# Double-buffered high and low parts of the rotated q and k, fewer stacking DMAs on one completion semaphore, and reordered Pool staging in the attention phase

A Trainium2 kernel in raw Bass, reviewed for correctness before it was run.

## The reference

~~~python
import numpy as np
import jax
import jax.numpy as jnp
def _softmax(x, axis=-1):
    return jax.nn.softmax(x, axis=axis)
def _gelu(x):
    return jax.nn.gelu(x, approximate=True)
def _silu(x):
    return jax.nn.silu(x)
def _sigmoid(x):
    return jax.nn.sigmoid(x)
def _layernorm(x, axis=-1, eps=1e-05):
    m = jnp.mean(x, axis=axis, keepdims=True)
    v = jnp.var(x, axis=axis, keepdims=True)
    return (x - m) / jnp.sqrt(v + eps)
def _scatter_add(tgt, idx, src, axis=0):
    return tgt.at[idx].add(src)
def _segment_sum(src, seg, n):
    return jax.ops.segment_sum(src, seg, n)
kernel_name = 'mk_seq_postln_d1_jaxref_r8_bbc902'
def setup_inputs(seed: int=0):
    np.random.seed(seed)
    _w = jnp.asarray
    def _L0_attn_setup():
        import jax, jax.numpy as jnp
        import numpy as np
        B, N, D = (4, 256, 128)
        H, HD = (16, 64)
        MAX_SEQ = 512
        INNER = H * HD
        def _rope_tables(n, head_dim):
            inv_freq = 1.0 / 10000.0 ** (jnp.arange(0, head_dim, 2, dtype=jnp.float32) / head_dim)
            pos = jnp.arange(n, dtype=jnp.float32)
            ang = pos[:, None] * inv_freq[None, :]
            return (jnp.sin(ang), jnp.cos(ang))
        key = jax.random.key(seed)
        ks = jax.random.split(key, 5)
        s = 0.02
        return {'x': jax.random.normal(ks[0], (B, N, D), dtype=jnp.float32), 'ln_gamma': jnp.ones((D,), jnp.float32), 'ln_beta': jnp.zeros((D,), jnp.float32), 'w_qkv': jax.random.normal(ks[1], (D, 3 * INNER), dtype=jnp.float32) * s, 'w_out': jax.random.normal(ks[2], (INNER, D), dtype=jnp.float32) * s, 'b_out': jnp.zeros((D,), jnp.float32)}
    _L0_attn_in = _L0_attn_setup()
    def _L0_ffn_setup():
        import jax, jax.numpy as jnp
        import numpy as np
        TOPK = 4
        key = jax.random.key(seed)
        ks = jax.random.split(key, 9)
        B, T, D = (4, 256, 128)
        E, H = (32, 128)
        HS = H * TOPK
        s = lambda k, shape, fan: jax.random.normal(k, shape, dtype=jnp.float32) / np.sqrt(fan)
        return {'x': jax.random.normal(ks[0], (B, T, D), dtype=jnp.float32), 'router_w': s(ks[1], (E, D), D), 'router_bias': jnp.zeros((E,), dtype=jnp.float32), 'gate_w': s(ks[2], (E, H, D), D), 'up_w': s(ks[3], (E, H, D), D), 'down_w': s(ks[4], (E, D, H), H), 'sgate_w': s(ks[5], (HS, D), D), 'sup_w': s(ks[6], (HS, D), D), 'sdown_w': s(ks[7], (D, HS), HS)}
    _L0_ffn_in = _L0_ffn_setup()
    _d = {'L0_attn_x': _L0_attn_in['x'], 'L0_attn_ln_gamma': _L0_attn_in['ln_gamma'], 'L0_attn_ln_beta': _L0_attn_in['ln_beta'], 'L0_attn_w_qkv': _L0_attn_in['w_qkv'], 'L0_attn_w_out': _L0_attn_in['w_out'], 'L0_attn_b_out': _L0_attn_in['b_out'], 'L0_ffn_router_w': _L0_ffn_in['router_w'], 'L0_ffn_router_bias': _L0_ffn_in['router_bias'], 'L0_ffn_gate_w': _L0_ffn_in['gate_w'], 'L0_ffn_up_w': _L0_ffn_in['up_w'], 'L0_ffn_down_w': _L0_ffn_in['down_w'], 'L0_ffn_sgate_w': _L0_ffn_in['sgate_w'], 'L0_ffn_sup_w': _L0_ffn_in['sup_w'], 'L0_ffn_sdown_w': _L0_ffn_in['sdown_w']}
    _x0 = _d['L0_attn_x']
    _d['L0_attn_x'] = jax.random.normal(jax.random.fold_in(jax.random.key(seed), 1), (4, 512, 128), dtype=_x0.dtype)
    del _x0
    return _d
def reference(L0_attn_x, L0_attn_ln_gamma, L0_attn_ln_beta, L0_attn_w_qkv, L0_attn_w_out, L0_attn_b_out, L0_ffn_router_w, L0_ffn_router_bias, L0_ffn_gate_w, L0_ffn_up_w, L0_ffn_down_w, L0_ffn_sgate_w, L0_ffn_sup_w, L0_ffn_sdown_w):
    def _L0_attn_ref(x, ln_gamma, ln_beta, w_qkv, w_out, b_out):
        import jax, jax.numpy as jnp
        import numpy as np
        B, N, D = (4, 256, 128)
        H, HD = (16, 64)
        MAX_SEQ = 512
        INNER = H * HD
        def _rope_tables(n, head_dim):
            inv_freq = 1.0 / 10000.0 ** (jnp.arange(0, head_dim, 2, dtype=jnp.float32) / head_dim)
            pos = jnp.arange(n, dtype=jnp.float32)
            ang = pos[:, None] * inv_freq[None, :]
            return (jnp.sin(ang), jnp.cos(ang))
        b, n, d = x.shape
        mu = jnp.mean(x, axis=-1, keepdims=True)
        var = jnp.var(x, axis=-1, keepdims=True)
        xn = (x - mu) / jnp.sqrt(var + 1e-05) * ln_gamma + ln_beta
        qkv = xn @ w_qkv
        q, k, v = jnp.split(qkv, 3, axis=-1)
        def to_heads(t):
            return t.reshape(b, n, H, HD).transpose(0, 2, 1, 3)
        q, k, v = (to_heads(q), to_heads(k), to_heads(v))
        sin, cos = _rope_tables(n, HD)
        sin = sin[None, None]
        cos = cos[None, None]
        half = HD // 2
        def rotate(t):
            t1, t2 = (t[..., :half], t[..., half:])
            return jnp.concatenate([t1 * cos - t2 * sin, t2 * cos + t1 * sin], axis=-1)
        qr, kr = (rotate(q), rotate(k))
        scale = HD ** (-0.5)
        scores = jnp.einsum('bhid,bhjd->bhij', qr, kr) * scale
        probs = jax.nn.softmax(scores, axis=-1)
        out = jnp.einsum('bhij,bhjd->bhid', probs, v)
        out = out.transpose(0, 2, 1, 3).reshape(b, n, INNER)
        return out @ w_out + b_out
    def _L0_ffn_ref(x, router_w, router_bias, gate_w, up_w, down_w, sgate_w, sup_w, sdown_w):
        import jax, jax.numpy as jnp
        import numpy as np
        TOPK = 4
        B, T, D = x.shape
        flat = x.reshape(B * T, D)
        logits = flat.astype(jnp.float32) @ router_w.T + router_bias
        scores = jax.nn.softmax(logits, axis=-1)
        topk_scores, topk_idx = jax.lax.top_k(scores, TOPK)
        topk_scores = topk_scores / jnp.clip(topk_scores.sum(axis=-1, keepdims=True), 1e-12, None)
        h = jax.nn.silu(jnp.einsum('nd,ehd->neh', flat, gate_w)) * jnp.einsum('nd,ehd->neh', flat, up_w)
        expert_out = jnp.einsum('neh,edh->ned', h, down_w)
        sel = jnp.take_along_axis(expert_out, topk_idx[:, :, None], axis=1)
        out = (sel * topk_scores.astype(flat.dtype)[:, :, None]).sum(axis=1)
        out = out + jax.nn.silu(flat @ sgate_w.T) * (flat @ sup_w.T) @ sdown_w.T
        return out.reshape(B, T, D)
    x = L0_attn_x
    x = _layernorm(x + _L0_attn_ref(x, L0_attn_ln_gamma, L0_attn_ln_beta, L0_attn_w_qkv, L0_attn_w_out, L0_attn_b_out), axis=-1)
    x = _layernorm(x + _L0_ffn_ref(x, L0_ffn_router_w, L0_ffn_router_bias, L0_ffn_gate_w, L0_ffn_up_w, L0_ffn_down_w, L0_ffn_sgate_w, L0_ffn_sup_w, L0_ffn_sdown_w), axis=-1)
    return x
_drawn_inputs = setup_inputs
def setup_inputs(seed=0):
    import zlib
    import numpy as np
    out = dict(_drawn_inputs(seed))
    spreads = {'L0_attn_ln_gamma': (1.0, 0.2),
     'L0_attn_ln_beta': (0.0, 0.1),
     'L0_attn_b_out': (0.0, 0.1),
     'L0_ffn_router_bias': (0.0, 0.1)}
    factors = {}
    for name, (base, spread) in spreads.items():
        noise = np.random.default_rng([zlib.crc32(name.encode()), seed]).standard_normal(out[name].shape)
        drawn = base * np.exp(spread * noise) if base else spread * noise
        out[name] = jnp.asarray(drawn.astype(out[name].dtype))
    for name, factor in factors.items():
        out[name] = (out[name] * factor).astype(out[name].dtype)
    return out
~~~

## The kernel before

This version passed the check below.

Parts that the change does not touch are left out, as marked.

~~~python
from contextlib import ExitStack
import numpy as np
import concourse.bass as bass
from concourse import mybir
F32 = mybir.dt.float32
F32R = mybir.dt.float32r
ALU = mybir.AluOpType
ACT = mybir.ActivationFunctionType
AX_X = mybir.AxisListType.X
P = 128
BATCH, SEQ, D = 4, 512, 128
HEADS, HEAD_DIM = 16, 64
TILES = SEQ // P
PAIRS = HEADS // 2
HEAD_SLOTS = BATCH * HEADS
EXPERTS, HIDDEN, TOP_K = 32, 128, 4
SHARED = 4
BLOCKS = EXPERTS + SHARED
ITEMS = BLOCKS * BATCH
EPS = 1e-5
HALF = HEAD_DIM // 2
def positive(eng, sem, value):
# ... lines 23 to 35 left out
def layer_program(nc, x, gamma, beta, wqkv, wout, bout, rope, router_w, router_b, ffn_w, out):
    with ExitStack() as ctx:
        def sb(name, shape, dt=F32):
            return ctx.enter_context(nc.sbuf_tensor(name, shape, dt))
        def sem(name):
            return ctx.enter_context(nc.semaphore(name))
        psum = ctx.enter_context(nc.psum_tensor("psum", [P, 8, 512], F32))
        ident = sb("ident", [P, P])
        gamma_c = sb("gamma_c", [P, 1])
        beta_c = sb("beta_c", [P, 1])
        eps_c = sb("eps_c", [P, 1])
        ones_c = sb("ones_c", [P, 1])
        bout_row = sb("bout_row", [P, D])
        rbias_row = sb("rbias_row", [P, EXPERTS])
        router_sb = sb("router_sb", [D, EXPERTS])
        rope_sb = sb("rope_sb", [P, 2, 2, SEQ])
        x_tok = sb("x_tok", [P, BATCH * TILES, D])
        normed_tok = sb("normed_tok", [P, BATCH * TILES, D])
        stats = sb("stats", [P, BATCH * TILES, 6])
        mean_var = sb("mean_var", [P, BATCH * TILES, 2])
        std = sb("std", [P, BATCH * TILES, 1])
        xT = sb("xT", [P, BATCH, SEQ])
        xT_hi = sb("xT_hi", [P, BATCH, SEQ], F32R)
        xT_lo = sb("xT_lo", [P, BATCH, SEQ], F32R)
        wqkv_raw = sb("wqkv_raw", [P, 3, P])
        wqkv_hi = sb("wqkv_hi", [P, 3, P], F32R)
        wqkv_lo = sb("wqkv_lo", [P, 3, P], F32R)
        wout_sb = sb("wout_sb", [P, PAIRS, 2, D])
        qk_flat = sb("qk_flat", [P, 2, SEQ])
        qk_swap = sb("qk_swap", [P, 2, SEQ])
        qk_hi = sb("qk_hi", [P, 2, SEQ], F32R)
        qk_lo = sb("qk_lo", [P, 2, SEQ], F32R)
        stacks = sb("stacks", [P, 2, 2, 3, SEQ], F32R)
        v_flat = sb("v_flat", [P, SEQ])
        v_parts = sb("v_parts", [P, 4, 2, TILES, P], F32R)
        neg_max = sb("neg_max", [P, 4, TILES])
        row_sum = sb("row_sum", [P, 4, TILES])
        inv_sum = sb("inv_sum", [P, 4, TILES])
        probs = sb("probs", [P, 4, TILES, SEQ])
        probsT_hi = sb("probsT_hi", [P, TILES, SEQ], F32R)
        probsT_lo = sb("probsT_lo", [P, TILES, SEQ], F32R)
        headT = sb("headT", [P, 2, SEQ])
        logits = sb("logits", [P, 16, EXPERTS])
        row_stat = sb("row_stat", [P, 4, 16])
        SENT = EXPERTS + 4
        scores_r = sb("scores_r", [P, 16, SENT])
        marked = sb("marked", [P, 16, SENT])
        top8 = sb("top8", [P, 16, 8])
        weights_tok = probs[:, 0, :, :].rearrange("p t (a e) -> p (t a) e", e=P)
        weightsT = sb("weightsT", [P, BATCH, SEQ], F32R)
        ffn_raw = sb("ffn_raw", [P, 2, 3, P])
        ffn_hi = sb("ffn_hi", [P, 2, 3, P], F32R)
        ffn_lo = sb("ffn_lo", [P, 2, 3, P], F32R)
        pick = sb("pick", [P, BLOCKS])
        pick_wide = sb("pick_wide", [P, 2, P], F32R)
# ... lines 91 to 101 left out
        summed = sem("summed")
        stats_done = sem("stats_done")
        var_done = sem("var_done")
        std_done = sem("std_done")
        rstd_done = sem("rstd_done")
        normed = sem("normed")
        norm_turned = sem("norm_turned")
        xT_done = sem("xT_done")
        xT_hi_done = sem("xT_hi_done")
        xT_lo_done = sem("xT_lo_done")
        resid_done = sem("resid_done")
        out_done = sem("out_done")
        wqkv_in = sem("wqkv_in")
        wout_in = sem("wout_in")
        wq_staged = [sem(f"wqkv_staged{m}") for m in range(3)]
        wq_step = sem("wq_step")
        q_projected, k_projected, v_projected = sem("q_projected"), sem("k_projected"), sem("v_projected")
        q_flat_done, k_flat_done, v_flat_done = sem("q_flat_done"), sem("k_flat_done"), sem("v_flat_done")
        swapped = [sem("q_swapped"), sem("k_swapped")]
        rope_step = sem("rope_step")
        turned_by = [sem("q_turned_by"), sem("k_turned_by")]
        qk_hi_done = [sem("q_hi_done"), sem("k_hi_done")]
        rotated = [sem("q_rotated"), sem("k_rotated")]
        stacked = [sem("q_stacked"), sem("k_stacked")]
        v_turned = sem("v_turned")
        v_hi_done, v_lo_done = sem("v_hi_done"), sem("v_lo_done")
        scored = sem("scored")
        maxed = sem("maxed")
        exped = sem("exped")
        inverted = sem("inverted")
        probs_turned = sem("probs_turned")
        probsT_hi_done, probsT_lo_done = sem("probsT_hi_done"), sem("probsT_lo_done")
        mixed = sem("mixed")
        headT_done = sem("headT_done")
        head_projected = sem("head_projected")
        y_added = sem("y_added")
        r_logits = sem("r_logits")
        r_step = sem("r_step")
        r_exp = sem("r_exp")
        r_sent = sem("r_sent")
        weights_done = sem("weights_done")
        weights_turned = sem("weights_turned")
        weightsT_copied = sem("weightsT_copied")
        weightsT_done = sem("weightsT_done")
        pick_step = sem("pick_step")
        ffn_in = [sem("ffn_in0"), sem("ffn_in1")]
        ffn_step = sem("ffn_step")
# ... lines 149 to 158 left out
        CONSTS = 16 * 7
        block = ctx.enter_context(nc.Block())
        def tiles_of(b):
            return slice(TILES * b, TILES * (b + 1))
        @block.sync
        def _(sp):
            for b in range(BATCH):
                sp.dma_start(x_tok[:, tiles_of(b), :], x_dram[:, b, :, :]).then_inc(x_in[b], 16)
                if b == 0:
                    sp.dma_start(wqkv_raw[:], wqkv[:, 0, :, :]).then_inc(wqkv_in, 16)
                    sp.dma_start(wout_sb[:], wout).then_inc(wout_in, 16)
            sp.dma_start(gamma_c[:], gamma).then_inc(consts_in, 16)
            sp.dma_start(beta_c[:], beta).then_inc(consts_in, 16)
            sp.dma_start(rope_sb[:], rope).then_inc(consts_in, 16)
            sp.dma_start(bout_row[:], bout).then_inc(consts_in, 16)
            sp.dma_start(rbias_row[:], router_b).then_inc(consts_in, 16)
            sp.dma_start(router_sb[:], router_w).then_inc(consts_in, 16)
            sp.dma_start(ffn_raw[:], ffn_w[:, 0:2, :, :]).then_inc(consts_in, 16)
            def value(v):
                if not isinstance(v, int):
                    sp.compute_val(v)
                return v
            def wait_all(*waits):
                for s, v in [(s, value(v)) for s, v in waits]:
                    positive(sp, s, v)
            def swap(m, done, w):
                wait_all((done, w + 1), (rotated[m], w))
                for piece in range(4):
                    src = HALF * piece
                    dst = HALF * (piece ^ 1)
                    sp.dma_start(qk_swap[dst:dst + HALF, m, :], qk_flat[src:src + HALF, m, :])\
                        .then_inc(swapped[m], 16)
            def stack(m, w, buf):
                wait_all((rotated[m], w + 1), (scored, 8 * w - 8))
                for s in range(2):
                    rows = slice(HEAD_DIM * s, HEAD_DIM * (s + 1))
                    top, low = slice(0, HEAD_DIM), slice(HEAD_DIM, P)
                    moves = [(stacks[top, buf, s, m, :], qk_hi), (stacks[low, buf, s, m, :], qk_lo)]
                    if m == 1:
                        moves += [(stacks[top, buf, s, 2, :], qk_lo), (stacks[low, buf, s, 2, :], qk_hi)]
                    for dst, src in moves:
                        sp.dma_start(dst.bitcast(F32), src[rows, m, :].bitcast(F32)).then_inc(stacked[m], 16)
            def slot(h, r, live):
                if r % 2 == 1 and live(5):
                    swap(0, q_flat_done, 4 * h + (r + 5) // 2)
                if r % 2 == 0 and live(4):
                    swap(1, k_flat_done, 4 * h + (r + 4) // 2)
                if r % 2 == 0 and live(2):
                    w, buf = 4 * h + (r + 2) // 2, (r + 2) // 2 % 2
                    stack(0, w, buf)
                    stack(1, w, buf)
                if r == 0 and live(8):
                    nxt = value(h + 1)
                    for m in range(3):
                        sp.wait_ge(wq_staged[m], nxt)
                    sp.dma_start(wqkv_raw[:], wqkv[:, bass.ds(nxt, 1), :, :].rearrange("p a m n -> p (a m) n"))\
                        .then_inc(wqkv_in, 16)
            run_slots(sp, slot, HEAD_SLOTS, 5, 4)
            for par in range(2):
                sp.wait_ge(ffn_staged, par + 1)
                sp.dma_start(ffn_raw[:, par, :, :], ffn_w[:, 2 + par, :, :]).then_inc(ffn_in[par], 16)
            with sp.Fori(1, BLOCKS // 2 - 1) as h:
                for par in range(2):
                    block_no, count = value(2 * h + (2 + par)), value(2 * h + (par + 1))
                    sp.wait_ge(ffn_staged, count)
                    sp.dma_start(ffn_raw[:, par, :, :],
                                 ffn_w[:, bass.ds(block_no, 1), :, :].rearrange("p a m n -> p (a m) n"))\
                        .then_inc(ffn_in[par], 16)
            for b in range(BATCH):
                sp.wait_ge(normed, 2 * BATCH + b + 1)
                sp.dma_start(out_dram[:, b, :, :], normed_tok[:, tiles_of(b), :]).then_inc(out_done, 16)
            sp.wait_ge(out_done, 16 * BATCH)
        @block.tensor
        def _(pe):
            def three(dst, w_hi, w_lo, m_hi, m_lo, start=True, stop=True):
                nc.tensor.matmul(dst, w_lo, m_hi, start=start, stop=False)
                nc.tensor.matmul(dst, w_hi, m_lo, start=False, stop=False)
                return nc.tensor.matmul(dst, w_hi, m_hi, start=False, stop=stop)
            def turn_normed(norm):
                for b in range(BATCH):
# ... lines 239 to 241 left out
                    mm.then_inc(norm_turned, 1)
            def turn_back(b):
                for i in range(TILES):
                    mm = nc.tensor.transpose(psum[:, 4 + b, i * P:(i + 1) * P], yT[:, b, i * P:(i + 1) * P], ident[:])
                mm.then_inc(back_turned, 1)
            pe.wait_ge(ident_step, 2)
            turn_normed(0)
            pe.wait_ge(xT_lo_done, BATCH)
            def slot(h, r, live):
                t = 8 * h + r
                for q in range(TILES):
                    c = 4 * t + q
                    if live(-2):
                        if q == 0:
                            pe.wait_ge(exped, 4 * (t - 1))
                        positive(pe, probsT_lo_done, c - 8 - 1)
                        for i in range(TILES):
                            mm = nc.tensor.transpose(psum[:, 2 + q % 2, i * P:(i + 1) * P],
                                                     probs[:, (r - 2) % 4, i, q * P:(q + 1) * P], ident[:])
                        mm.then_inc(probs_turned, 1)
                    if live(0):
                        if q == 0 and r % 2 == 0:
                            w = 4 * h + r // 2
                            pe.wait_ge(stacked[0], 64 * w + 64)
                            pe.wait_ge(stacked[1], 128 * w + 128)
                        positive(pe, exped, c - 1)
                        st = stacks[:, r // 2 % 2, r % 2]
                        lhs = st[:, 0, q * P:(q + 1) * P]
                        nc.tensor.matmul(psum[:, q % 2, :], lhs, st[:, 2, :], start=True, stop=False)
                        nc.tensor.matmul(psum[:, q % 2, :], lhs, st[:, 1, :], start=False, stop=True)\
                            .then_inc(scored, 1)
                    back = 2 if q >= 2 else 3
                    if live(-back):
                        j, rr = (q + 2) % 4, (r - back) % 8
                        pe.wait_ge(probsT_lo_done, c - 10 + 1)
                        if j == 0:
                            positive(pe, headT_done, t - back - 1)
                            pair = 4 * h + (r - back) // 2
                            pe.wait_ge(v_lo_done, pair + 1)
                        lhs = v_parts[:, rr // 2, rr % 2, j, :]
                        dst = psum[:, 4 + rr % 2, :]
                        nc.tensor.matmul(dst, lhs, probsT_lo[:, j, :], start=(j == 0), stop=False)
                        nc.tensor.matmul(dst, lhs, probsT_hi[:, j, :], start=False, stop=(j == 3))\
                            .then_inc(mixed, 1)
                    if r % 2 == 1 and live(5):
                        b = (r + 5) // 2 % 4
                        w = 4 * h + (r + 5) // 2
                        if q == 1:
                            positive(pe, v_lo_done, w - 1)
                            positive(pe, k_flat_done, w)
                            pe.wait_ge(wq_staged[0], h + 1 + (r + 5) // 8)
                            three(psum[:, 6, :], wqkv_hi[:, 0, :], wqkv_lo[:, 0, :], xT_hi[:, b, :],
                                  xT_lo[:, b, :]).then_inc(q_projected, 1)
                        if q == 3:
                            pe.wait_ge(q_flat_done, w + 1)
                            pe.wait_ge(wq_staged[1], h + 1 + (r + 5) // 8)
                            three(psum[:, 6, :], wqkv_hi[:, 1, :], wqkv_lo[:, 1, :], xT_hi[:, b, :],
                                  xT_lo[:, b, :]).then_inc(k_projected, 1)
                    if r % 2 == 0 and live(2):
                        b = (r + 2) // 2 % 4
                        w = 4 * h + (r + 2) // 2
# ... lines 303 to 307 left out
                        if q == 3:
# ... lines 309 to 312 left out
                            mm.then_inc(v_turned, 1)
                    if q == 3 and live(-3):
                        s = (r - 3) % 2
                        if isinstance(t, int) and t == 3:
                            pe.wait_ge(wout_in, 16)
                        pe.wait_ge(headT_done, t - 3 + 1)
                        positive(pe, y_added, t - 3)
                        weights = wout_sb[:, bass.ds(h + (r - 3) // 8, 1), s, :].rearrange("p a d -> p (a d)")
                        for i in range(TILES):
# ... lines 322 to 341 left out
            def ffn_slot(h, r, live):
                k, par, b = 8 * h + r, r // 4, r % 4
                if live(0):
                    if b == 0:
                        pe.wait_ge(ffn_staged, 2 * h + par + 1)
                    positive(pe, silu_done, k)
                    three(psum[:, 4, :], ffn_hi[:, par, 0, :], ffn_lo[:, par, 0, :], xT_hi[:, b, :],
                          xT_lo[:, b, :]).then_inc(gated, 1)
                    positive(pe, hidden_done, k)
                    three(psum[:, 5, :], ffn_hi[:, par, 1, :], ffn_lo[:, par, 1, :], xT_hi[:, b, :],
                          xT_lo[:, b, :]).then_inc(upped, 1)
                    if isinstance(k, int) and k < BATCH:
                        pe.wait_ge(weightsT_done, BATCH)
                    positive(pe, hidden_w_done, k)
                    nc.tensor.matmul(psum[:, 6, :], pick_wide[:, par, :], weightsT[:, b, :],
                                     start=True, stop=True).then_inc(spread, 1)
                if live(-2):
                    r2 = (r - 2) % 8
                    par2, b2 = r2 // 4, r2 % 4
                    first = isinstance(k, int) and k - 2 < BATCH
                    last = isinstance(k, int) and k - 2 >= ITEMS - BATCH
                    pe.wait_ge(hidden_lo_done, k - 2 + 1)
                    three(psum[:, b2, :], ffn_hi[:, par2, 2, :], ffn_lo[:, par2, 2, :], hidden_hi[:, r2 % 2, :],
# ... lines 365 to 371 left out
        def _(act):
            def norm_std(norm):
                for b in range(BATCH):
                    act.wait_ge(var_done, BATCH * norm + b + 1)
                    if norm == 0 and b == 0:
                        act.wait_ge(eps_set, 1)
                    nc.scalar.activation(std[:, tiles_of(b), :], mean_var[:, tiles_of(b), 1:2], ACT.Sqrt,
                                         bias=eps_c[:, 0:1]).then_inc(std_done, 1)
            def high_parts(norm):
                for b in range(BATCH):
                    act.wait_ge(xT_done, BATCH * norm + b + 1)
                    nc.scalar.activation(xT_hi[:, b, :], xT[:, b, :], ACT.Copy).then_inc(xT_hi_done, 1)
            norm_std(0)
            high_parts(0)
            def slot(h, r, live):
                t = 8 * h + r
                for q in range(TILES):
                    c = 4 * t + q
                    if live(-2):
                        act.wait_ge(probs_turned, c - 8 + 1)
                        positive(act, mixed, c - 8 - 3)
                        nc.scalar.activation(probsT_hi[:, q, :], psum[:, 2 + q % 2, :], ACT.Copy)\
                            .then_inc(probsT_hi_done, 1)
                    if live(0):
                        act.wait_ge(maxed, c + 1)
                        if q == 0:
                            positive(act, probs_turned, 4 * t - 12)
                        nc.scalar.activation(probs[:, r % 4, q, :], psum[:, q % 2, :], ACT.Exp,
                                             bias=neg_max[:, r % 4, q:q + 1],
                                             accum_out=row_sum[:, r % 4, q:q + 1]).then_inc(exped, 1)
                    if q == 1 and live(-3):
                        act.wait_ge(mixed, 4 * t - 8)
                        positive(act, head_projected, t - 3 - 1)
                        nc.scalar.activation(headT[:, (r - 3) % 2, :], psum[:, 4 + (r - 3) % 2, :], ACT.Copy)\
                            .then_inc(headT_done, 1)
                    if r % 2 == 1 and q == 2 and live(5):
                        w = 4 * h + (r + 5) // 2
                        act.wait_ge(q_projected, w + 1)
                        positive(act, rotated[0], w)
                        nc.scalar.activation(qk_flat[:, 0, :], psum[:, 6, :], ACT.Copy).then_inc(q_flat_done, 1)
                    if r % 2 == 0 and q == 0 and live(4):
                        w = 4 * h + (r + 4) // 2
                        act.wait_ge(k_projected, w + 1)
                        positive(act, rotated[1], w)
                        nc.scalar.activation(qk_flat[:, 1, :], psum[:, 6, :], ACT.Copy).then_inc(k_flat_done, 1)
                    if r % 2 == 0 and q == 2 and live(2):
                        w = 4 * h + (r + 2) // 2
                        act.wait_ge(v_projected, w + 1)
                        positive(act, v_turned, w)
                        nc.scalar.activation(v_flat[:], psum[:, 6, :], ACT.Copy).then_inc(v_flat_done, 1)
                    for m, when in ((0, r % 2 == 0 and q == 3 and live(4)), (1, r % 2 == 1 and q == 1 and live(3))):
                        if when:
                            w = 4 * h + (r + 4 - m) // 2
                            act.wait_ge(turned_by[m], w + 1)
                            positive(act, stacked[m], (64 + 64 * m) * w)
                            nc.scalar.activation(qk_hi[:, m, :], qk_flat[:, m, :], ACT.Copy)\
                                .then_inc(qk_hi_done[m], 1)
                    if r % 2 == 1 and q == 0 and live(1):
                        w, buf = 4 * h + (r + 1) // 2, (r + 1) // 2 % 4
                        act.wait_ge(v_turned, w + 1)
                        positive(act, mixed, 8 * w - 24)
                        nc.scalar.activation(
                            v_parts[:, buf, :, :, 0:HEAD_DIM].rearrange("p s i d -> p i s d"),
                            psum[:, 6, :].rearrange("p (i s d) -> p i s d", i=TILES, s=2),
                            ACT.Copy).then_inc(v_hi_done, 1)
            run_slots(act, slot, HEAD_SLOTS, 5, 4)
            norm_std(1)
            for b in range(BATCH):
                act.wait_ge(norm_turned, BATCH + b + 1)
                nc.scalar.activation(xT[:, b, :], psum[:, b, :], ACT.Copy).then_inc(xT_done, 1)
            high_parts(1)
            act.wait_ge(r_step, 3)
            nc.scalar.activation(scores_r[:, :, 0:EXPERTS], logits[:], ACT.Exp).then_inc(r_exp, 1)
            for b in range(BATCH):
                act.wait_ge(weights_turned, b + 1)
                nc.scalar.activation(weightsT[:, b, :], psum[:, b, :], ACT.Copy).then_inc(weightsT_copied, 1)
            def ffn_slot(h, r, live):
                k = 8 * h + r
                if live(0):
                    act.wait_ge(gated, k + 1)
                    positive(act, hidden_done, k - 1)
                    nc.scalar.activation(silu[:, r % 2, :], psum[:, 4, :], ACT.Silu).then_inc(silu_done, 1)
                if live(-1):
                    act.wait_ge(hidden_w_done, k)
                    positive(act, downed, k - 2)
                    nc.scalar.activation(hidden_hi[:, (r - 1) % 2, :], hidden_w[:, (r - 1) % 2, :], ACT.Copy)\
                        .then_inc(hidden_hi_done, 1)
            run_slots(act, ffn_slot, ITEMS, 0, 1)
            for b in range(BATCH):
                act.wait_ge(downed, ITEMS - BATCH + b + 1)
                nc.scalar.activation(yT[:, b, :], psum[:, b, :], ACT.Copy).then_inc(ffn_y_out, 1)
            norm_std(2)
        @block.vector
        def _(dve):
# ... lines 466 to 502 left out
            def slot(h, r, live):
                t = 8 * h + r
                for q in range(TILES):
                    c = 4 * t + q
                    if live(0):
                        dve.wait_ge(scored, c + 1)
                        if q == 0:
                            positive(dve, exped, 4 * t - 12)
                        nc.vector.tensor_reduce(neg_max[:, r % 4, q:q + 1], psum[:, q % 2, :], AX_X, ALU.max,
                                                negate=True).then_inc(maxed, 1)
                    if live(-2):
                        dve.wait_ge(probsT_hi_done, c - 8 + 1)
                        nc.vector.tensor_tensor(probsT_lo[:, q, :], psum[:, 2 + q % 2, :],
                                                probsT_hi[:, q, :].bitcast(F32), ALU.subtract)\
                            .then_inc(probsT_lo_done, 1)
                    if q == 0 and live(-1):
                        dve.wait_ge(exped, 4 * t)
                        positive(dve, y_added, t - 4)
                        nc.vector.reciprocal(inv_sum[:, (r - 1) % 4, :], row_sum[:, (r - 1) % 4, :])\
                            .then_inc(inverted, 1)
                    if q == 0 and r % 2 == 1 and live(1):
                        w, buf = 4 * h + (r + 1) // 2, (r + 1) // 2 % 4
                        dve.wait_ge(v_hi_done, w + 1)
                        for s in range(2):
                            ins = nc.vector.tensor_tensor(
                                v_parts[:, buf, s, :, HEAD_DIM:P],
                                psum[:, 6, :].rearrange("p (i s d) -> p i s d", i=TILES, s=2)[:, :, s, :],
                                v_parts[:, buf, s, :, 0:HEAD_DIM].bitcast(F32), ALU.subtract)
                        ins.then_inc(v_lo_done, 1)
                    if q == 1 and live(-4):
                        b = (r - 4) // 2 % 4
                        dve.wait_ge(head_projected, t - 3)
                        positive(dve, y_added, t - 4)
                        if isinstance(t, int) and t == 4:
                            dve.wait_ge(resid_done, 1)
                        for i in range(TILES):
# ... lines 539 to 587 left out
            nc.vector.tensor_copy(weights_tok[:, :, EXPERTS:2 * EXPERTS], chosen).then_inc(weights_done, 1)
            lo_rows = slice(EXPERTS, 2 * EXPERTS)
            for b in range(BATCH):
                dve.wait_ge(weightsT_copied, b + 1)
# ... lines 592 to 594 left out
            def ffn_slot(h, r, live):
                k = 8 * h + r
                if live(0):
# ... lines 598 to 602 left out
                    dve.wait_ge(hidden_done, k + 1)
                    positive(dve, hidden_lo_done, k - 1)
                    nc.vector.tensor_tensor(hidden_w[:, r % 2, :], psum[:, 6, :], hidden[:, r % 2, :], ALU.mult)\
                        .then_inc(hidden_w_done, 1)
# ... lines 607 to 610 left out
            for b in range(BATCH):
                norm_apply(2, b)
        @block.gpsimd
        def _(pool):
            nc.gpsimd.memset(ident[:], 0.0).then_inc(ident_step, 1)
            pool.wait_ge(ident_step, 1)
            nc.gpsimd.affine_select(out=ident[:], in_=ident[:], compare_op=ALU.not_equal, fill=1.0, base=0,
                                    pattern=[[-1, P]], channel_multiplier=1).then_inc(ident_step, 1)
            picks = [0]
            def pick_chain(ins):
                picks[0] += 1
                ins.then_inc(pick_step, 1)
                pool.wait_ge(pick_step, picks[0])
            pick_chain(nc.gpsimd.memset(pick[:], 0.0))
            for first in (0, EXPERTS):
                pick_chain(nc.gpsimd.affine_select(out=pick[:, 0:EXPERTS], in_=pick[:, 0:EXPERTS],
                                                   compare_op=ALU.not_equal, fill=1.0, base=-first,
                                                   pattern=[[-1, EXPERTS]], channel_multiplier=1))
            pick_chain(nc.gpsimd.affine_select(out=pick[:, EXPERTS:BLOCKS], in_=pick[:, EXPERTS:BLOCKS],
                                               compare_op=ALU.not_equal, fill=1.0, base=-2 * EXPERTS,
                                               pattern=[[0, SHARED]], channel_multiplier=1))
            nc.gpsimd.memset(scores_r[:, :, EXPERTS:SENT], -1.0).then_inc(r_sent, 1)
            pick_chain(nc.gpsimd.memset(ones_c[:], 1.0))
            rope_n, wq_n, ffn_n = [0], [0], [0]
            def split(hi, lo, raw, step, base, beside=None):
                one = ones_c[:, 0:1]
                if len(raw.shape) == 3:
                    one = one.rearrange("p (a b) -> p a b", a=1)
                nc.gpsimd.tensor_tensor(hi, raw, one.broadcast_to(list(raw.shape)), ALU.mult).then_inc(step, 1)
                if beside:
                    beside()
                pool.wait_ge(step, base + 1)
                return nc.gpsimd.tensor_tensor(lo, raw, hi.bitcast(F32), ALU.subtract)
            def stage_qkv(m, n):
                pool.wait_ge(wqkv_in, 16 * n + 16)
                used = (q_projected, k_projected, v_projected)[m]
                positive(pool, used, 4 * n)
                split(wqkv_hi[:, m, :], wqkv_lo[:, m, :], wqkv_raw[:, m, :], wq_step, 3 * n + m)\
                    .then_inc(wq_staged[m], 1)
            def rotate(m, w):
                done = (q_flat_done, k_flat_done)[m]
                pool.wait_ge(done, w + 1)
                pool.wait_ge(swapped[m], 64 * w + 64)
                nc.gpsimd.tensor_tensor(qk_flat[:, m, :], qk_flat[:, m, :], rope_sb[:, m, 0, :], ALU.mult)
                nc.gpsimd.tensor_tensor(qk_swap[:, m, :], qk_swap[:, m, :], rope_sb[:, m, 1, :], ALU.mult)\
                    .then_inc(rope_step, 1)
                pool.wait_ge(rope_step, 2 * w + m + 1)
                nc.gpsimd.tensor_tensor(qk_flat[:, m, :], qk_flat[:, m, :], qk_swap[:, m, :], ALU.add)\
                    .then_inc(turned_by[m], 1)
            def low_parts(m, w):
                pool.wait_ge(qk_hi_done[m], w + 1)
                nc.gpsimd.tensor_tensor(qk_lo[:, m, :], qk_flat[:, m, :], qk_hi[:, m, :].bitcast(F32),
                                        ALU.subtract).then_inc(rotated[m], 1)
            for m in range(3):
                stage_qkv(m, 0)
            pool.wait_ge(consts_in, CONSTS)
            pool.wait_ge(normed, BATCH)
            nc.gpsimd.tensor_tensor(x_tok[:], x_tok[:], bout_row[:].rearrange("p (a d) -> p a d", a=1)
                                    .broadcast_to([P, BATCH * TILES, D]), ALU.add).then_inc(resid_done, 1)
            def slot(h, r, live):
                t = 8 * h + r
                if r % 2 == 0 and live(4):
                    w = 4 * h + (r + 4) // 2
                    rotate(0, w)
                    rotate(1, w)
                    low_parts(0, w)
                    low_parts(1, w)
                if r == 2 and live(6):
                    stage_qkv(0, h + 1)
                    stage_qkv(1, h + 1)
                if r == 5 and live(0) and live(3):
                    stage_qkv(2, h + 1)
            run_slots(pool, slot, HEAD_SLOTS, 5, 4)
            pool.wait_ge(probs_turned, 4 * HEAD_SLOTS)
            nc.gpsimd.memset(weights_tok[:, :, 2 * EXPERTS:P], 0.0).then_inc(pick_step, 1)
            pool.wait_ge(pick_step, picks[0] + 1)
            nc.gpsimd.memset(weights_tok[:, :, 2 * EXPERTS:2 * EXPERTS + 1], 1.0).then_inc(r_sent, 1)
            def stage_block(h, par):
                e = 2 * h + par
                if isinstance(h, int) and h == 0:
                    pool.wait_ge(consts_in, CONSTS)
                else:
                    pool.wait_ge(ffn_in[par], 16 * h)
                positive(pool, downed, 4 * e - 4)
                def widen():
                    nc.gpsimd.tensor_copy(pick_wide[:, par, :], pick[:, bass.ds(e, 1)].broadcast_to([P, P]))
                split(ffn_hi[:, par, :, :], ffn_lo[:, par, :, :], ffn_raw[:, par, :, :], ffn_step, e, widen)\
                    .then_inc(ffn_staged, 1)
            stage_block(0, 0)
            stage_block(0, 1)
            def ffn_slot(h, r, live):
                k, par = 8 * h + r, r // 4
                if live(0):
                    pool.wait_ge(hidden_hi_done, k + 1)
                    nc.gpsimd.tensor_tensor(hidden_lo[:, r % 2, :], hidden_w[:, r % 2, :],
                                            hidden_hi[:, r % 2, :].bitcast(F32), ALU.subtract)\
                        .then_inc(hidden_lo_done, 1)
                if r % 4 == 0 and live(4) and (not isinstance(h, int) or h > 0 or par == 1):
                    if par == 0:
                        stage_block(h, 1)
# ... lines 711 to 713 left out
def rope_tables():
    inv_freq = (np.float32(1.0) / np.float32(10000.0) ** (np.arange(0, HEAD_DIM, 2, dtype=np.float32) / np.float32(HEAD_DIM)))
    ang = np.arange(SEQ, dtype=np.float32)[None, :] * inv_freq.astype(np.float32)[:, None]
    cos, sin = np.cos(ang), np.sin(ang)
    cos = np.concatenate([cos] * 4, 0)
    sin = np.concatenate([-sin, sin] * 2, 0)
    k = np.stack([cos, sin], 1)
    return np.ascontiguousarray(np.stack([k * np.float32(HEAD_DIM ** -0.5), k], 1).astype(np.float32))
def kernel(**inputs):
    import numpy as _np
# ... lines 724 to 727 left out
    wqkv = a["L0_attn_w_qkv"].reshape(D, 3, PAIRS, P).transpose(0, 2, 1, 3)
    wo = a["L0_attn_w_out"].reshape(PAIRS, 2, HEAD_DIM, D).transpose(2, 0, 1, 3)
    wo = _np.concatenate([wo, wo], 0)
    gate = _np.concatenate([a["L0_ffn_gate_w"], a["L0_ffn_sgate_w"].reshape(SHARED, HIDDEN, D)], 0).transpose(2, 0, 1)
    up = _np.concatenate([a["L0_ffn_up_w"], a["L0_ffn_sup_w"].reshape(SHARED, HIDDEN, D)], 0).transpose(2, 0, 1)
    down = _np.concatenate([a["L0_ffn_down_w"].transpose(2, 0, 1),
                            a["L0_ffn_sdown_w"].reshape(D, SHARED, HIDDEN).transpose(2, 1, 0)], 1)
    ffn = _np.stack([gate, up, down], 2)
    arrays = {
        "x": a["L0_attn_x"],
# ... lines 738 to 749 left out
    args = [nc.dram_tensor(k, v.shape, _mybir.dt.from_np(v.dtype), kind="ExternalInput").ap()
            for k, v in arrays.items()]
    out = nc.dram_tensor("out_0", (BATCH, SEQ, D), _mybir.dt.float32, kind="ExternalOutput").ap()
# ... lines 753 to 756 left out
~~~

## The change

The change gives `qk_hi` and `qk_lo` two buffers, so that the split of the next head pair no longer waits for the stacking DMAs of the pair before it. The q and k stacking routines become one, with eight DMAs per pair instead of twelve, all counted on a single `stacked` semaphore at 128 per pair. ACT now waits only for the pair two back, one of its copies moves a quarter slot later, and Pool stages the next q and k weights before the rotation. The aim is fewer DMA starts and more overlap around the score matmuls.

~~~diff
--- before.py
+++ after.py
@@ -62,10 +62,10 @@
         wqkv_lo = sb("wqkv_lo", [P, 3, P], F32R)
         wout_sb = sb("wout_sb", [P, PAIRS, 2, D])
         qk_flat = sb("qk_flat", [P, 2, SEQ])
         qk_swap = sb("qk_swap", [P, 2, SEQ])
-        qk_hi = sb("qk_hi", [P, 2, SEQ], F32R)
-        qk_lo = sb("qk_lo", [P, 2, SEQ], F32R)
+        qk_hi = sb("qk_hi", [P, 2, 2, SEQ], F32R)
+        qk_lo = sb("qk_lo", [P, 2, 2, SEQ], F32R)
         stacks = sb("stacks", [P, 2, 2, 3, SEQ], F32R)
         v_flat = sb("v_flat", [P, SEQ])
         v_parts = sb("v_parts", [P, 4, 2, TILES, P], F32R)
         neg_max = sb("neg_max", [P, 4, TILES])
@@ -121,9 +121,9 @@
         rope_step = sem("rope_step")
         turned_by = [sem("q_turned_by"), sem("k_turned_by")]
         qk_hi_done = [sem("q_hi_done"), sem("k_hi_done")]
         rotated = [sem("q_rotated"), sem("k_rotated")]
-        stacked = [sem("q_stacked"), sem("k_stacked")]
+        stacked = sem("stacked")
         v_turned = sem("v_turned")
         v_hi_done, v_lo_done = sem("v_hi_done"), sem("v_lo_done")
         scored = sem("scored")
         maxed = sem("maxed")
@@ -187,27 +187,26 @@
                     src = HALF * piece
                     dst = HALF * (piece ^ 1)
                     sp.dma_start(qk_swap[dst:dst + HALF, m, :], qk_flat[src:src + HALF, m, :])\
                         .then_inc(swapped[m], 16)
-            def stack(m, w, buf):
-                wait_all((rotated[m], w + 1), (scored, 8 * w - 8))
+            def stack(w, buf):
+                wait_all((rotated[0], w + 1), (rotated[1], w + 1), (scored, 8 * w - 8))
+                top, low = slice(0, HEAD_DIM), slice(HEAD_DIM, P)
                 for s in range(2):
                     rows = slice(HEAD_DIM * s, HEAD_DIM * (s + 1))
-                    top, low = slice(0, HEAD_DIM), slice(HEAD_DIM, P)
-                    moves = [(stacks[top, buf, s, m, :], qk_hi), (stacks[low, buf, s, m, :], qk_lo)]
-                    if m == 1:
-                        moves += [(stacks[top, buf, s, 2, :], qk_lo), (stacks[low, buf, s, 2, :], qk_hi)]
-                    for dst, src in moves:
-                        sp.dma_start(dst.bitcast(F32), src[rows, m, :].bitcast(F32)).then_inc(stacked[m], 16)
+                    for dst, src in ((stacks[top, buf, s, 0:2, :], qk_hi[rows, buf, :, :]),
+                                     (stacks[low, buf, s, 0:2, :], qk_lo[rows, buf, :, :]),
+                                     (stacks[top, buf, s, 2, :], qk_lo[rows, buf, 1, :]),
+                                     (stacks[low, buf, s, 2, :], qk_hi[rows, buf, 1, :])):
+                        sp.dma_start(dst.bitcast(F32), src.bitcast(F32)).then_inc(stacked, 16)
             def slot(h, r, live):
                 if r % 2 == 1 and live(5):
                     swap(0, q_flat_done, 4 * h + (r + 5) // 2)
                 if r % 2 == 0 and live(4):
                     swap(1, k_flat_done, 4 * h + (r + 4) // 2)
                 if r % 2 == 0 and live(2):
                     w, buf = 4 * h + (r + 2) // 2, (r + 2) // 2 % 2
-                    stack(0, w, buf)
-                    stack(1, w, buf)
+                    stack(w, buf)
                 if r == 0 and live(8):
                     nxt = value(h + 1)
                     for m in range(3):
                         sp.wait_ge(wq_staged[m], nxt)
@@ -261,10 +260,9 @@
                         mm.then_inc(probs_turned, 1)
                     if live(0):
                         if q == 0 and r % 2 == 0:
                             w = 4 * h + r // 2
-                            pe.wait_ge(stacked[0], 64 * w + 64)
-                            pe.wait_ge(stacked[1], 128 * w + 128)
+                            pe.wait_ge(stacked, 128 * w + 128)
                         positive(pe, exped, c - 1)
                         st = stacks[:, r // 2 % 2, r % 2]
                         lhs = st[:, 0, q * P:(q + 1) * P]
                         nc.tensor.matmul(psum[:, q % 2, :], lhs, st[:, 2, :], start=True, stop=False)
@@ -418,14 +416,14 @@
                         w = 4 * h + (r + 2) // 2
                         act.wait_ge(v_projected, w + 1)
                         positive(act, v_turned, w)
                         nc.scalar.activation(v_flat[:], psum[:, 6, :], ACT.Copy).then_inc(v_flat_done, 1)
-                    for m, when in ((0, r % 2 == 0 and q == 3 and live(4)), (1, r % 2 == 1 and q == 1 and live(3))):
+                    for m, when in ((0, r % 2 == 0 and q == 3 and live(4)), (1, r % 2 == 1 and q == 2 and live(3))):
                         if when:
                             w = 4 * h + (r + 4 - m) // 2
                             act.wait_ge(turned_by[m], w + 1)
-                            positive(act, stacked[m], (64 + 64 * m) * w)
-                            nc.scalar.activation(qk_hi[:, m, :], qk_flat[:, m, :], ACT.Copy)\
+                            positive(act, stacked, 128 * w - 128)
+                            nc.scalar.activation(qk_hi[:, (r + 4 - m) // 2 % 2, m, :], qk_flat[:, m, :], ACT.Copy)\
                                 .then_inc(qk_hi_done[m], 1)
                     if r % 2 == 1 and q == 0 and live(1):
                         w, buf = 4 * h + (r + 1) // 2, (r + 1) // 2 % 4
                         act.wait_ge(v_turned, w + 1)
@@ -656,11 +654,11 @@
                     .then_inc(rope_step, 1)
                 pool.wait_ge(rope_step, 2 * w + m + 1)
                 nc.gpsimd.tensor_tensor(qk_flat[:, m, :], qk_flat[:, m, :], qk_swap[:, m, :], ALU.add)\
                     .then_inc(turned_by[m], 1)
-            def low_parts(m, w):
+            def low_parts(m, w, buf):
                 pool.wait_ge(qk_hi_done[m], w + 1)
-                nc.gpsimd.tensor_tensor(qk_lo[:, m, :], qk_flat[:, m, :], qk_hi[:, m, :].bitcast(F32),
+                nc.gpsimd.tensor_tensor(qk_lo[:, buf, m, :], qk_flat[:, m, :], qk_hi[:, buf, m, :].bitcast(F32),
                                         ALU.subtract).then_inc(rotated[m], 1)
             for m in range(3):
                 stage_qkv(m, 0)
             pool.wait_ge(consts_in, CONSTS)
@@ -668,17 +666,17 @@
             nc.gpsimd.tensor_tensor(x_tok[:], x_tok[:], bout_row[:].rearrange("p (a d) -> p a d", a=1)
                                     .broadcast_to([P, BATCH * TILES, D]), ALU.add).then_inc(resid_done, 1)
             def slot(h, r, live):
                 t = 8 * h + r
-                if r % 2 == 0 and live(4):
-                    w = 4 * h + (r + 4) // 2
-                    rotate(0, w)
-                    rotate(1, w)
-                    low_parts(0, w)
-                    low_parts(1, w)
                 if r == 2 and live(6):
                     stage_qkv(0, h + 1)
                     stage_qkv(1, h + 1)
+                if r % 2 == 0 and live(4):
+                    w, buf = 4 * h + (r + 4) // 2, (r + 4) // 2 % 2
+                    rotate(0, w)
+                    rotate(1, w)
+                    low_parts(0, w, buf)
+                    low_parts(1, w, buf)
                 if r == 5 and live(0) and live(3):
                     stage_qkv(2, h + 1)
             run_slots(pool, slot, HEAD_SLOTS, 5, 4)
             pool.wait_ge(probs_turned, 4 * HEAD_SLOTS)
~~~

## The check

The check is the build for the chip, then a run in the instruction-level simulator with its race detector on. The run must end, and the outputs must be finite and agree with the reference within bounds. The ways it can end:

A. it passes
B. a data race: two accesses to the same memory (SBUF, PSUM or DRAM) that nothing orders, a PSUM bank conflict among them
C. a semaphore race: a wait that different increments can meet, or an increment or clear that is not ordered with a wait and can change what the wait sees
D. deadlock or hang: instructions wait on each other for ever, whether the build finds the cycle, the simulator stops, or the run times out
E. NaN or inf turns up in an output or on the way
F. wrong values: finite, but they differ from the reference by more than the check allows
G. a read of memory that was never written or still holds another tile's data, or an access out of bounds
H. the build refuses the kernel: no space, an operand or instruction that the hardware rules do not allow, or a check of the builder such as low-precision accumulation
I. the chip stops the program with an error

## The review, before the run

Notation: pair w owns slots 2w and 2w+1. There are 32 pairs and 64 slots.

**qk_hi and qk_lo reuse: safe.** ACT writes buffer w%2 after `positive(act, stacked, 128 * w - 128)`, which covers stacks 0..w-2. Pool writes `qk_lo` after `qk_hi_done[m]`, so it inherits that wait. The buffer indices agree: `(r + 4 - m) // 2 % 2` on ACT, `(r + 4) // 2 % 2` on Pool and `(r + 2) // 2 % 2` on SP are all w%2.

**stacks reuse: safe.** SP waits for `scored` ≥ 8w-8, which means pair w-2 has been fully scored. Both `rotated` waits cover the sources.

**Layout: safe.** The `0:2` moves place q and k high parts on top and low parts below. Plane 2 gets k low on top and k high below, as before. Both sides are [64, 2, 512].

**Counts: safe.** Eight DMAs of 16 make 128 per pair, and PE waits for `128 * w + 128`. The maximum is 4096, which the old k semaphore also reached.

**Deadlock: none found.**
- Pool now stages for h+1 before rotating w=4h+3.
- Staging needs `q_projected` and `k_projected` ≥ 4h+4, which PE produces in slot 8h+1. It also needs the weight DMA from SP slot 8h.
- Neither depends on `rotate(0, 4h+3)`, whose result ACT first needs in slot 8h+2 at q=3.
- Moving ACT's k copy to q=2 puts it after `q_flat`. That needs `q_projected`, whose weights Pool now stages before the rotation, and `rotated[0]` of the previous pair, which Pool's `low_parts(0, ...)` delivers first.

**Space: tight.** The visible SBUF tensors now total about 210.8 KB per partition, against about 208 KiB usable. The FFN buffers are hidden. They must be mostly views already, but even one real 4 KiB buffer among them would now overflow.

**Two batches in flight on `stacked`: the doubtful place.** Previously ACT waited for every earlier stack before producing `qk_hi` of w, so batches w-1 and w could not overlap. That wait now lags by one pair. The Trainium skill's page "DMA: Bandwidth & Descriptors" warns that two DMAs in flight on one semaphore can fill each other's count, and that a shared queue does not order their completion.

For most pairs another chain replaces the lost order:
- Before `stack(w)` in slot 2w-2, SP runs `swap(1, k_flat_done, ...)` for pair w+1.
- That waits for ACT's k copy in slot 2w-2 at q=0, which follows the exp of that slot in ACT's program.
- The exp needs `maxed`, which needs `scored`, which PE issues only after `pe.wait_ge(stacked, 128 * w + 128)` for pair w-1, a count of 128w.
- So stack w-1 has landed. At w=1 this works too, because slot 0 swaps for pair 2.

At the end it does not hold. For w=31, SP is at slot 60 and `live(4)` is false (60+4=64), so there is no swap. `stack(31)` then waits only for both `rotated` ≥ 32 and `scored` ≥ 240.
- `rotated` comes from ACT slot 59 at q=2, whose `stacked` wait is 128·30=3840.
- `scored` 240 is PE's last score of slot 59.
- PE waits for `stack(30)`, at 3968, only in slot 60.

No wait therefore places `stack(30)`'s completion before `stack(31)`'s start. Increments from `stack(31)` can help reach 3968 while part of `stack(30)` is missing, and PE would then read incomplete `stacks`. Timing probably hides this, since the two issues are well over a slot apart. A detector that follows ordering should still object. The other DMA semaphores here, such as one `x_in` per batch and `ffn_in0`/`ffn_in1`, keep at most one batch per count.

**Numerics.** The same products are formed from the same parts, so wrong values are unlikely if the order holds.

The least trusted place is PE's `stacked` wait for the second-to-last pair.

A 0.35, B 0.05, C 0.44, D 0.03, E 0.01, F 0.02, G 0.01, H 0.08, I 0.01

Forecast: C

## The result

The version failed with a semaphore race.

~~~text
SemaphoreRace: SP (I-382) increments semaphore 141:stacked from 3968 to 3984 and is not ordered after PE (I-1891)'s wait for it >= 3968, which can be met by SP (I-371) (incremented it to 3856), SP (I-372) (incremented it to 3872), SP (I-373) (incremented it to 3888), SP (I-374) (incremented it to 3904), SP (I-375) (incremented it to 3920), SP (I-376) (incremented it to 3936), SP (I-377) (incremented it to 3952), SP (I-378) (incremented it to 3968) and also by SP (I-372) (incremented it to 3872), SP (I-373) (incremented it to 3888), SP (I-374) (incremented it to 3904), SP (I-375) (incremented it to 3920), SP (I-376) (incremented it to 3936), SP (I-377) (incremented it to 3952), SP (I-378) (incremented it to 3968) and this update: on hardware the wait may pass after either.
~~~

## The repair

A later version passed the same check. Against the failing version:

~~~diff
--- before.py
+++ after.py
@@ -116,19 +116,19 @@
         wq_staged = [sem(f"wqkv_staged{m}") for m in range(3)]
         wq_step = sem("wq_step")
         q_projected, k_projected, v_projected = sem("q_projected"), sem("k_projected"), sem("v_projected")
         q_flat_done, k_flat_done, v_flat_done = sem("q_flat_done"), sem("k_flat_done"), sem("v_flat_done")
         swapped = [sem("q_swapped"), sem("k_swapped")]
         rope_step = sem("rope_step")
         turned_by = [sem("q_turned_by"), sem("k_turned_by")]
         qk_hi_done = [sem("q_hi_done"), sem("k_hi_done")]
         rotated = [sem("q_rotated"), sem("k_rotated")]
-        stacked = sem("stacked")
+        stacked = [sem("stacked0"), sem("stacked1")]
         v_turned = sem("v_turned")
         v_hi_done, v_lo_done = sem("v_hi_done"), sem("v_lo_done")
         scored = sem("scored")
         maxed = sem("maxed")
         exped = sem("exped")
         inverted = sem("inverted")
         probs_turned = sem("probs_turned")
         probsT_hi_done, probsT_lo_done = sem("probsT_hi_done"), sem("probsT_lo_done")
         mixed = sem("mixed")
@@ -191,19 +191,19 @@
             def stack(w, buf):
                 wait_all((rotated[0], w + 1), (rotated[1], w + 1), (scored, 8 * w - 8))
                 top, low = slice(0, HEAD_DIM), slice(HEAD_DIM, P)
                 for s in range(2):
                     rows = slice(HEAD_DIM * s, HEAD_DIM * (s + 1))
                     for dst, src in ((stacks[top, buf, s, 0:2, :], qk_hi[rows, buf, :, :]),
                                      (stacks[low, buf, s, 0:2, :], qk_lo[rows, buf, :, :]),
                                      (stacks[top, buf, s, 2, :], qk_lo[rows, buf, 1, :]),
                                      (stacks[low, buf, s, 2, :], qk_hi[rows, buf, 1, :])):
-                        sp.dma_start(dst.bitcast(F32), src.bitcast(F32)).then_inc(stacked, 16)
+                        sp.dma_start(dst.bitcast(F32), src.bitcast(F32)).then_inc(stacked[buf], 16)
             def slot(h, r, live):
                 if r % 2 == 1 and live(5):
                     swap(0, q_flat_done, 4 * h + (r + 5) // 2)
                 if r % 2 == 0 and live(4):
                     swap(1, k_flat_done, 4 * h + (r + 4) // 2)
                 if r % 2 == 0 and live(2):
                     w, buf = 4 * h + (r + 2) // 2, (r + 2) // 2 % 2
                     stack(w, buf)
                 if r == 0 and live(8):
@@ -254,20 +254,19 @@
                         if q == 0:
                             pe.wait_ge(exped, 4 * (t - 1))
                         positive(pe, probsT_lo_done, c - 8 - 1)
                         for i in range(TILES):
                             mm = nc.tensor.transpose(psum[:, 2 + q % 2, i * P:(i + 1) * P],
                                                      probs[:, (r - 2) % 4, i, q * P:(q + 1) * P], ident[:])
                         mm.then_inc(probs_turned, 1)
                     if live(0):
                         if q == 0 and r % 2 == 0:
-                            w = 4 * h + r // 2
-                            pe.wait_ge(stacked, 128 * w + 128)
+                            pe.wait_ge(stacked[r // 2 % 2], 128 * (2 * h + r // 4 + 1))
                         positive(pe, exped, c - 1)
                         st = stacks[:, r // 2 % 2, r % 2]
                         lhs = st[:, 0, q * P:(q + 1) * P]
                         nc.tensor.matmul(psum[:, q % 2, :], lhs, st[:, 2, :], start=True, stop=False)
                         nc.tensor.matmul(psum[:, q % 2, :], lhs, st[:, 1, :], start=False, stop=True)\
                             .then_inc(scored, 1)
                     back = 2 if q >= 2 else 3
                     if live(-back):
                         j, rr = (q + 2) % 4, (r - back) % 8
@@ -415,20 +414,21 @@
                     if r % 2 == 0 and q == 2 and live(2):
                         w = 4 * h + (r + 2) // 2
                         act.wait_ge(v_projected, w + 1)
                         positive(act, v_turned, w)
                         nc.scalar.activation(v_flat[:], psum[:, 6, :], ACT.Copy).then_inc(v_flat_done, 1)
                     for m, when in ((0, r % 2 == 0 and q == 3 and live(4)), (1, r % 2 == 1 and q == 2 and live(3))):
                         if when:
                             w = 4 * h + (r + 4 - m) // 2
                             act.wait_ge(turned_by[m], w + 1)
-                            positive(act, stacked, 128 * w - 128)
-                            nc.scalar.activation(qk_hi[:, (r + 4 - m) // 2 % 2, m, :], qk_flat[:, m, :], ACT.Copy)\
+                            buf = (r + 4 - m) // 2 % 2
+                            positive(act, stacked[buf], 128 * (2 * h + (r + 4 - m) // 4))
+                            nc.scalar.activation(qk_hi[:, buf, m, :], qk_flat[:, m, :], ACT.Copy)\
                                 .then_inc(qk_hi_done[m], 1)
                     if r % 2 == 1 and q == 0 and live(1):
                         w, buf = 4 * h + (r + 1) // 2, (r + 1) // 2 % 4
                         act.wait_ge(v_turned, w + 1)
                         positive(act, mixed, 8 * w - 24)
                         nc.scalar.activation(
                             v_parts[:, buf, :, :, 0:HEAD_DIM].rearrange("p s i d -> p i s d"),
                             psum[:, 6, :].rearrange("p (i s d) -> p i s d", i=TILES, s=2),
                             ACT.Copy).then_inc(v_hi_done, 1)
~~~

## Why

**The fault.** One line removed an order that another relied on. `stacked = sem("stacked")` counts the DMAs of every pair on one semaphore, 128 per pair; each of the two old semaphores also counted every pair. `positive(act, stacked, 128 * w - 128)` lets ACT start pair w when only the pairs up to w-2 are known to have landed.

Before the change, ACT waited for `positive(act, stacked[m], (64 + 64 * m) * w)`, which covers every earlier stack. Pool's `rotated[m]` follows that copy, and SP's `stack` waits for `rotated`. No batch could therefore begin until the last one on its semaphore was complete.

**The arithmetic of the message.** PE waits for `128 * w + 128`, and 3968 = 128·30 + 128, so the waiter is at pair 30. The count before stack(30) is 128·30 = 3840. Its eight DMAs raise it to 3856, 3872 and so on up to 3968, which matches I-371 to I-378. I-382 raises it from 3968 to 3984, so it is the first DMA of stack(31). The three numbers between fit the three waits in `wait_all`, with no swap among them. The body of `positive` is left out, so that count is only consistent.

The alternative in the message drops I-371 and adds I-382: seven increments of stack(30) and one of stack(31) also reach 3968. PE could then pass while one move into `stacks` buffer 0 is missing.

**Why the last pair.** For earlier pairs another chain orders the batches:
- In slot 2w-2, SP runs `swap(1, k_flat_done, 4 * h + (r + 4) // 2)` before `stack(w, buf)`.
- That swap needs ACT's k copy of the same slot, which follows the slot's first exp.
- The exp needs `maxed`, which needs `scored`, which PE issues after its `stacked` wait for pair w-1.

At slot 60, where stack(31) is issued, `live(4)` would mean slot 64 of 64, so there is no swap. What remains is weaker:
- `rotated` ≥ 32 leads back to ACT's wait for 3840.
- `scored` ≥ 8·31-8 = 240 is reached at the end of slot 59.
- PE waits for 3968 only at slot 60.

Nothing puts stack(31)'s increments after that wait or after stack(30)'s completion.

**The repair.** `stacked = [sem("stacked0"), sem("stacked1")]` and `.then_inc(stacked[buf], 16)` put neighbouring pairs on different semaphores. Two batches on one semaphore are now w-2 and w. The existing wait `(scored, 8 * w - 8)` means PE has scored pair w-2, and it did so after its own `stacked` wait for w-2. ACT's wait before pair w also requires that batch.

The other two edits are the matching counts. PE's `128 * (2 * h + r // 4 + 1)` is 128·(w//2 + 1). ACT's `128 * (2 * h + (r + 4 - m) // 4)` is 128·(w//2), the earlier pairs of the same buffer. Pairs 30 and 31 each wait for 2048 on their own semaphore.

This cures the fault. The lost order is not restored. Batches that may overlap no longer feed the same count.

**What is not at fault.** The merged moves, the second `qk_hi` and `qk_lo` buffers with their indices, the ACT copy at `q == 2` and Pool's new staging order all remain in the version that passed.

Returning ACT's wait to `128 * w` on one semaphore should also order the batches, at the cost of the overlap (not run). No run shows the semaphore line and ACT's wait changed separately. The report names one race and does not say whether others would have followed.

## On a chip

It could do harm: the skill page "DMA: Bandwidth & Descriptors" says that two DMAs in flight on one semaphore can meet a wait before the earlier one has landed, and reports stale data from this on trn2. PE would then read an incomplete `stacks` buffer for pair 30 and give wrong scores. By the code, stack(30) can be issued once ACT's k copy early in slot 58 is done, and stack(31) waits for the last score of slot 59, so a stack(30) DMA would probably have to be very late; no chip run is shown.

## The review in hindsight

The review was right and chose the letter of the result. The deciding step was not stopping when the chain through `swap` and `scored` closed the question for most pairs, but asking whether it exists on the last trip. There it found "`live(4)` is false (60+4=64), so there is no swap".

It then listed the waits that remain, with values 3840, 32 and 240, against PE's 3968. That gave the wait value that the tool later named, and the pair and the batch that the tool's counts point to. It also kept apart what timing hides and what ordering proves: "A detector that follows ordering should still object."

It started from the right place by asking what the old ACT wait had guaranteed beyond protecting `qk_hi`. The other areas it closed, namely buffer indices, layout, the eight DMAs of 16 per pair and Pool's order, all stand unchanged in the version that passed; the wait counts were redone for the two semaphores. Its concern about space did not come about, since the build was accepted.

## What to carry to other kernels

When a second buffer lets a wait be relaxed by one trip, ask what else that wait ordered. It may have been what kept two batches of DMAs from counting on one semaphore together. If each buffer gets its own semaphore, as in the repair here, recount every wait on it and check that some wait still orders two successive batches on the same semaphore. Check the order again on the last trips, where a guard such as `live(4)` may drop the instructions that happened to provide it.
